# A change to a kernel

A Trainium2 kernel in raw Bass. Each change is traced through the code before it is run; then its result is given, and at the end why.

## The inputs

From the reference program:

~~~python
kernel_name = 'mk_macaron_d1_jaxref_r4_137a34'
_drawn_inputs = setup_inputs
def setup_inputs(seed: int=0):
    np.random.seed(seed)
    _w = jnp.asarray
    def _L0_attn_setup():
        import jax, jax.numpy as jnp
        import numpy as np
        B, N, C = (4, 1370, 256)
        H, DH = (16, C // 16)
        N_ROPE = 1369
        def _rotate_half(x):
            x1, x2 = jnp.split(x, 2, axis=-1)
            return jnp.concatenate([-x2, x1], axis=-1)
        def _rope_apply(x, sin, cos):
            return x * cos + _rotate_half(x) * sin
        key = jax.random.key(seed)
        ks = jax.random.split(key, 7)
        return {'x': jax.random.normal(ks[0], (B, N, C), dtype=jnp.float32), 'sin': jax.random.normal(ks[1], (N_ROPE, DH), dtype=jnp.float32), 'cos': jax.random.normal(ks[2], (N_ROPE, DH), dtype=jnp.float32), 'w_qkv': jax.random.normal(ks[3], (C, 3 * C), dtype=jnp.float32) * C ** (-0.5), 'b_qkv': jax.random.normal(ks[4], (3 * C,), dtype=jnp.float32) * 0.02, 'w_proj': jax.random.normal(ks[5], (C, C), dtype=jnp.float32) * C ** (-0.5), 'b_proj': jax.random.normal(ks[6], (C,), dtype=jnp.float32) * 0.02}
    _L0_attn_in = _L0_attn_setup()
    def _L0_ffn_setup():
        import jax, jax.numpy as jnp
        import numpy as np
        B, T, D, F_FF, E, TOP_K = (8, 512, 256, 1024, 8, 2)
        CAP_FACTOR = 1.25
        key = jax.random.key(seed)
        ks = jax.random.split(key, 7)
        s = 0.02
        return {'x': jax.random.normal(ks[0], (B, T, D), dtype=jnp.float32), 'w_router': jax.random.normal(ks[1], (D, E), dtype=jnp.float32) * s, 'b_router': jnp.zeros((E,), dtype=jnp.float32), 'w1': jax.random.normal(ks[2], (E, D, F_FF), dtype=jnp.float32) * s, 'b1': jnp.zeros((E, F_FF), dtype=jnp.float32), 'w2': jax.random.normal(ks[3], (E, F_FF, D), dtype=jnp.float32) * s, 'b2': jnp.zeros((E, D), dtype=jnp.float32)}
    _L0_ffn_in = _L0_ffn_setup()
    _d = {'L0_attn_x': _L0_attn_in['x'], 'L0_attn_sin': _L0_attn_in['sin'], 'L0_attn_cos': _L0_attn_in['cos'], 'L0_attn_w_qkv': _L0_attn_in['w_qkv'], 'L0_attn_b_qkv': _L0_attn_in['b_qkv'], 'L0_attn_w_proj': _L0_attn_in['w_proj'], 'L0_attn_b_proj': _L0_attn_in['b_proj'], 'L0_ffn_w_router': _L0_ffn_in['w_router'], 'L0_ffn_b_router': _L0_ffn_in['b_router'], 'L0_ffn_w1': _L0_ffn_in['w1'], 'L0_ffn_b1': _L0_ffn_in['b1'], 'L0_ffn_w2': _L0_ffn_in['w2'], 'L0_ffn_b2': _L0_ffn_in['b2']}
    _x0 = _d['L0_attn_x']
    _d['L0_attn_x'] = jax.random.normal(jax.random.fold_in(jax.random.key(seed), 1), (2, 2048, 256), dtype=_x0.dtype)
    del _x0
    return _d
def setup_inputs(seed=0):
    import zlib
    import numpy as np
    out = dict(_drawn_inputs(seed))
    spreads = {'L0_ffn_b_router': (0.0, 0.1), 'L0_ffn_b1': (0.0, 0.318), 'L0_ffn_b2': (0.0, 0.1)}
    factors = {}
    for name, (base, spread) in spreads.items():
        noise = np.random.default_rng([zlib.crc32(name.encode()), seed]).standard_normal(out[name].shape)
        drawn = base * np.exp(spread * noise) if base else spread * noise
        out[name] = jnp.asarray(drawn.astype(out[name].dtype))
    for name, factor in factors.items():
        out[name] = (out[name] * factor).astype(out[name].dtype)
    return out
~~~

## The kernel

This version passes the check below. Parts that the changes do not touch are left out, as marked.

~~~python
from contextlib import ExitStack
import concourse.bass as bass
from concourse import mybir
F32, F32R, BF16, I32 = mybir.dt.float32, mybir.dt.float32r, mybir.dt.bfloat16, mybir.dt.int32
ALU = mybir.AluOpType
ACT = mybir.ActivationFunctionType
AX = mybir.AxisListType
P = 128
B, T, D = 2, 2048, 256
N = B * T
KD = D // P
H, DH = 16, 16
# ... lines 13 to 20 left out
CHUNK = 512
CT = CHUNK // P
NCH = N // CHUNK
# ... lines 24 to 28 left out
KT = T // P
PARTS = 3
SPLIT = 6
QROWS = SPLIT * DH
MROWS = QROWS + PARTS
LEAD = 4
FT = 4
HT = P // DH
HH = CAP // 2
def wait(eng, sem, value):
    if not isinstance(value, int) or value > 0:
        eng.wait_ge(sem, value)
def hold(eng, sem, value, passed):
    if not isinstance(value, int) or value > 0:
# ... lines 43 to 46 left out
class Steps:
    def __init__(self, eng, sem):
        self.eng, self.sem, self.base, self.n = eng, sem, 0, 0
    def add(self, ins):
        ins.then_inc(self.sem, 1)
        self.n += 1
    def settle(self):
        self.eng.wait_ge(self.sem, self.base + self.n)
# ... lines 55 to 58 left out
def pair_loop(eng, steps, head, body, pairs):
    head()
    at = steps.n if steps else 0
    body(0, False)
    per = steps.n - at if steps else 0
    with eng.Fori(1, pairs - 1) as i:
# ... lines 65 to 70 left out
def build(nc, x, sin, cos, w_qkv, b_qkv, w_proj, b_proj, w_router, b_router, w1, b1, w2, b2, out):
# ... lines 72 to 86 left out
    with ctx:
# ... lines 88 to 93 left out
        before = sb(ctx, "before", [P, P], BF16)
# ... lines 95 to 122 left out
        def setup(scope):
# ... lines 124 to 135 left out
            def gpsimd(pool):
# ... lines 137 to 139 left out
                steps.settle()
# ... lines 141 to 145 left out
                steps.settle()
# ... lines 147 to 153 left out
                steps.settle()
# ... lines 155 to 291 left out
        def route(m, project, XR, start=None):
            tag = f"r{m}"
            with ExitStack() as scope:
# ... lines 295 to 337 left out
                def _(sp):
                    if not project:
# ... lines 340 to 346 left out
                        with sp.Fori(1, NCH // 2) as i:
# ... lines 348 to 357 left out
                    def load(i, q):
                        if not isinstance(i, int) or i > 0:
# ... lines 360 to 367 left out
                    def store(c):
                        sp.wait_ge(x_ready, c + 1)
                        sp.dma_start(resid[m][bass.ds(c * CHUNK, CHUNK), :].rearrange("(t p) d -> p t d", p=P),
                                     XR[:, bass.ds(c * CT, CT), :]).then_inc(x_stored, 16)
                        hold(sp, x_stored, 16 * (c + 1), passed[2])
# ... lines 373 to 375 left out
                    for q in range(2):
                        load(1, q)
                        store(q)
# ... lines 379 to 381 left out
                    with sp.Fori(2, NCH // 2) as i:
                        for q in range(2):
                            load(i, q)
                            store(2 * i + q - 2)
                    for c in (NCH - 2, NCH - 1):
                        store(c)
                @block.tensor
                def _(pe):
# ... lines 390 to 431 left out
                    pair_loop(pe, None, head, body, NCH // 2)
                @block.scalar
                def _(act):
# ... lines 435 to 452 left out
                    pair_loop(act, None, head, body, NCH // 2)
                @block.gpsimd
                def _(pool):
# ... lines 456 to 474 left out
                    pair_loop(pool, None, head, body, NCH // 2)
                    for q in range(2):
                        pool.wait_ge(scattered[q], 128 * (NCH // 2))
                    pool.wait_ge(spare_ready, 32)
                @block.vector
                def _(dve):
# ... lines 481 to 497 left out
                    def choose(c, q):
# ... lines 499 to 501 left out
                        steps.settle()
                        for k, src in enumerate((lg[q], l2[q])):
                            steps.add(nc.vector.tensor_reduce(out=top[q][:, k, :], in_=src[:], axis=AX.X, op=ALU.max))
                            steps.settle()
                            steps.add(nc.vector.tensor_tensor(out=eq[q][:, k], in0=src[:], in1=bc(top[q][:, k, :]), op=ALU.is_equal))
                            steps.settle()
                            steps.add(nc.vector.tensor_tensor(out=hit[:, k], in0=eq[q][:, k], in1=em8[:], op=ALU.mult))
                            steps.settle()
                            steps.add(nc.vector.tensor_reduce(out=em[q][:, k, :], in_=hit[:, k], axis=AX.X, op=ALU.min))
                            steps.settle()
                            steps.add(nc.vector.tensor_tensor(out=oh[q][:, k], in0=em8[:], in1=bc(em[q][:, k, :]), op=ALU.is_equal))
                            steps.settle()
                            if k == 0:
                                steps.add(nc.vector.scalar_tensor_tensor(out=l2[q][:], in0=oh[q][:, 0], scalar=-3e38,
                                                                         in1=lg[q][:], op0=ALU.mult, op1=ALU.add))
                                steps.settle()
# ... lines 518 to 521 left out
                    def place(c, q, n):
# ... lines 523 to 527 left out
                        steps.settle()
# ... lines 529 to 533 left out
                        steps.settle()
# ... lines 535 to 538 left out
                        steps.settle()
                        steps.add(nc.vector.tensor_tensor(out=off[:], in0=off[:], in1=trash[:, :, bass.ds(c * CT, CT)], op=ALU.subtract))
                        steps.add(nc.vector.tensor_tensor(out=gate[:, 1, :], in0=ex[q][:, :, NE], in1=gate[:, 0, :], op=ALU.mult))
                        steps.settle()
                        steps.add(nc.vector.tensor_tensor(out=off[:], in0=off[:], in1=keep[:], op=ALU.mult))
                        steps.add(nc.vector.tensor_tensor(out=gate[:], in0=gate[:], in1=keep[:], op=ALU.mult))
                        steps.settle()
# ... lines 546 to 548 left out
                        steps.settle()
                        steps.add(nc.vector.tensor_scalar(gsum[:, 0, :], gsum[:, 0, :], 1e-6, 2.0, ALU.max, ALU.mult))
                        steps.settle()
                        steps.add(nc.vector.reciprocal(gsum[:, 1, :], gsum[:, 0, :]))
                        steps.settle()
# ... lines 554 to 574 left out
                    def body(i, last):
                        for q in range(2):
# ... lines 577 to 586 left out
                            if project and isinstance(i, int) and c == 0:
                                dve.wait_ge(den_loaded, 16)
                                nc.vector.reciprocal(den[:], den[:]).then_inc(den_inv, 1)
                    pair_loop(dve, steps, head, body, NCH // 2)
        def experts(m):
            tag = f"e{m}"
            with ExitStack() as scope:
# ... lines 594 to 620 left out
                def _(sp):
# ... lines 622 to 634 left out
                    with sp.Fori(0, NE // 2 - 1) as i:
# ... lines 636 to 740 left out
                        dve.wait_ge(o_out, n + 1)
                        nc.vector.tensor_scalar(Y[q][:, j, :], y[:], XE[q][:, j, D:D + 1], None, ALU.mult).then_inc(y_made, 1)
                    def head():
                        low1(0, 0)
                        evacuate(0, 0)
                    def body(i, last):
                        for q in range(2):
                            e = 2 * i + q
                            for f in range(KF):
                                hidden(e, f)
                            if not (last and q):
                                evacuate(e + 1, 1 - q)
                            wait(dve, added, 16 * SLOT_TILES * (e - 1))
                            for j in range(SLOT_TILES):
                                result(e, q, j)
                                if j == 0 and not (last and q):
                                    low1(e + 1, 1 - q)
                    pair_loop(dve, None, head, body, NE // 2)
                    if prep:
                        prep.vector(dve)
                @block.gpsimd
                def _(pool):
                    if m == 0:
                        prep.gpsimd(pool)
                        pool.wait_ge(resid_ready[0], 64)
                    def low2(e, q):
                        pool.wait_ge(w2_hi, e + 1)
                        nc.gpsimd.tensor_tensor(out=W2s[1][:], in0=W2[q][:], in1=W2s[0][:], op=ALU.subtract).then_inc(w2_lo, 1)
                    def body(i, last):
                        for q in range(2):
                            e = 2 * i + q
                            low2(e, q)
                            wait(pool, added, 16 * SLOT_TILES * e)
                            for j in range(SLOT_TILES):
                                hold(pool, y_made, SLOT_TILES * e + j + 1, passed[1])
                                nc.gpsimd.indirect_dma_start(
                                    out=resid[m], out_offset=bass.IndirectOffsetOnAxis(ap=XE[q][:].bitcast(I32)[:, j, D + 1:D + 2], axis=0),
                                    in_=Y[q][:, j, :], in_offset=None, compute_op=ALU.add).then_inc(added, 16)
                    pair_loop(pool, None, lambda: None, body, NE // 2)
                    pool.wait_ge(added, 16 * SLOT_TILES * NE)
        def load_parts(sp, n, dq, dk, sm):
            for s in range(2):
                at = 0
                for part, copies in ((0, 3), (1, 2), (2, 1)):
                    rows = slice((s * SPLIT + at) * HALF, (s * SPLIT + at + copies) * HALF)
                    view = qk_parts.rearrange("(b w g a s h d) t -> w s b g h a d t", b=B, w=2, g=FT // 2, a=PARTS, s=2, h=HT)
                    at_head = (bass.ds(n // H, 1), bass.ds((n // HT) % 2, 1), bass.ds(n % HT, 1))
                    qs = view[(0, s) + at_head + (part,)].rearrange("b g h d t -> (b g h d) t")
                    ks = view[(1, s) + at_head + (slice(0, copies),)].rearrange("b g h a d t -> (b g h) a d t")
                    sp.dma_start(dq[rows, :], qs.unsqueeze(0).to_broadcast([copies, HALF, T])).then_inc(sm, 16)
                    sp.dma_start(dk[rows, :], ks[0]).then_inc(sm, 16)
                    at += copies
        def qkv(VA, XR, mq0, mk0, m_loaded):
            with ExitStack() as scope:
                nb = norm_buffers(scope, "q", XR)
                RING = 4
                LAG = 2
                ta = [sb(scope, f"ta{r}", [P, CHUNK]) for r in range(2)]
                tb = [sb(scope, f"tb{r}", [P, CHUNK]) for r in range(2)]
                tr = [sb(scope, f"tr{r}", [P, CHUNK]) for r in range(RING)]
                rem = [sb(scope, f"rem{r}", [P, CHUNK]) for r in range(RING)]
                spl = [sb(scope, f"spl{r}", [P, PARTS, CHUNK], BF16) for r in range(RING)]
                pQ = ps(scope, "pQ", [P, 2, CHUNK])
                pV = ps(scope, "pV", [P, 2, 2, D])
                steps_sem = sem("dve_stepsq")
                x_loaded = pair("x_loadedq")
                q_made, q_read, summed = sem("q_made"), sem("q_read"), sem("summed")
                hi, rem_made, mid, low = sem("hi"), sem("rem_made"), sem("mid"), sem("low")
                v_made, v_out = sem("v_made"), sem("v_out")
                stored = [sem(f"parts_stored{r}") for r in range(RING)]
                block = scope.enter_context(nc.Block())
                ITEMS = 2 * FT
                @block.sync
                def _(sp):
                    def load(c, q, n):
                        wait(sp, x_loaded[q], 16 * n)
                        sp.dma_start(XR[:, bass.ds(c * CT, CT), :],
                                     resid[0][bass.ds(c * CHUNK, CHUNK), :].rearrange("(t p) d -> p t d", p=P)).then_inc(x_loaded[q], 16)
                    for q in range(2):
                        load(q, q, 0)
# ... lines 821 to 828 stand in the diff
                            b, qc = i // 2, 2 * (i % 2) + q
# ... lines 830 to 838 stand in the diff
                def _(pe):
                    def turn(c, q):
                        norm_turn(pe, nb, c, q)
                    def body(i, last):
                        for q in range(2):
                            c = 2 * i + q
                            pe.wait_ge(nb.xT_ready, c + 1)
                            for f in range(FT):
                                if f == 3 and not (last and q):
                                    turn(c + 1, 1 - q)
                                wait(pe, q_read, FT * c + f - 1)
                                for k in range(KD):
                                    ins = nc.tensor.matmul(pQ[:, f % 2, :], wqk[:, k, f * P:(f + 1) * P], nb.xT[q][:, k, :],
                                                           start=(k == 0), stop=(k == KD - 1))
                                ins.then_inc(q_made, 1)
                                if f not in (1, 2):
                                    continue
                                g = f - 1
                                wait(pe, v_out, 2 * c + g - 1)
                                for j in range(2):
                                    for k in range(KD):
                                        t = 2 * g + j
                                        ins = nc.tensor.matmul(pV[:, g, j, :], nb.xT[q][:, k, t * P:(t + 1) * P], wv[:, k, :],
                                                               start=(k == 0), stop=(k == KD - 1))
                                ins.then_inc(v_made, 1)
                    pair_loop(pe, None, lambda: turn(0, 0), body, NCH // 2)
                @block.scalar
                def _(act):
                    def evacuate(c, q):
                        wait(act, q_made, FT * (c - 1))
                        norm_evacuate(act, nb, c, q)
                    def high(n, r, uses):
                        act.wait_ge(summed, n + 1)
                        wait(act, stored[r], 16 * uses)
                        nc.scalar.activation(spl[r][:, 0, :], tr[r][:], ACT.Copy).then_inc(hi, 1)
                    def middle(n, r):
                        act.wait_ge(rem_made, n + 1)
                        nc.scalar.activation(spl[r][:, 1, :], rem[r][:], ACT.Copy).then_inc(mid, 1)
                    def body(i, last):
                        for k in range(ITEMS):
                            n = ITEMS * i + k
                            if k % FT == 3 and not (last and k >= FT):
                                evacuate(2 * i + k // FT + 1, 1 - k // FT)
                            high(n, k % RING, 2 * i + k // RING)
                            if not (isinstance(i, int) and i == 0 and k < LAG):
                                middle(n - LAG, (k - LAG) % RING)
                    pair_loop(act, None, lambda: evacuate(0, 0), body, NCH // 2)
                    total = ITEMS * (NCH // 2)
                    for n in range(total - LAG, total):
                        middle(n, n % RING)
                @block.gpsimd
                def _(pool):
                    def add(n, k):
                        pool.wait_ge(q_read, n + 1)
                        wait(pool, rem_made, n - RING + 1)
                        nc.gpsimd.tensor_tensor(out=tr[k % RING][:], in0=ta[k % 2][:], in1=tb[k % 2][:], op=ALU.add).then_inc(summed, 1)
                    def lowest(n, r):
                        pool.wait_ge(mid, n + 1)
                        nc.gpsimd.tensor_tensor(out=spl[r][:, 2, :], in0=rem[r][:], in1=spl[r][:, 1, :], op=ALU.subtract).then_inc(low, 1)
                    def body(i, last):
                        for k in range(ITEMS):
                            n = ITEMS * i + k
                            if k % FT == 0 and not (last and k >= FT):
                                norm_rstd(pool, nb, 2 * i + k // FT + 1, 1 - k // FT)
                            add(n, k)
                            if not (isinstance(i, int) and i == 0 and k < LAG + 1):
                                lowest(n - LAG - 1, (k - LAG - 1) % RING)
                    pair_loop(pool, None, lambda: norm_rstd(pool, nb, 0, 0), body, NCH // 2)
                    total = ITEMS * (NCH // 2)
                    for n in range(total - LAG - 1, total):
                        lowest(n, n % RING)
                    pool.wait_ge(nb.normed, NCH)
                    pool.wait_ge(low, total)
                @block.vector
                def _(dve):
                    steps = Steps(dve, steps_sem)
                    def stats(c, q, n):
                        hold(dve, x_loaded[q], 16 * (n + 1), passed[0])
                        norm_stats(nb, steps, c, q)
                    def rope(n, k, qc):
# ... lines 919 to 938 left out
                    def body(i, last):
                        for k in range(ITEMS):
                            n = ITEMS * i + k
# ... lines 942 to 949 left out
                            if not (isinstance(i, int) and i == 0 and k < LAG):
# ... lines 951 to 956 left out
                    pair_loop(dve, steps, head, body, NCH // 2)
                    total = ITEMS * (NCH // 2)
                    for n in range(total - LAG, total):
                        remainder(n, n % RING)
                    dve.wait_ge(v_out, 2 * NCH)
        def attention(VA, XR, mq0, mk0, m_loaded):
            with ExitStack() as scope:
                mq = [mq0, sb(scope, "mq1", [QROWS, T], BF16)]
                mk = [mk0, sb(scope, "mk1", [QROWS, T], BF16)]
                eq = [sb(scope, f"eq{q}", [MROWS, T], BF16) for q in range(2)]
                ek = [sb(scope, f"ek{q}", [MROWS, T], BF16) for q in range(2)]
                RING = 4
                pt = [sb(scope, f"pt{r}", [P, T]) for r in range(RING)]
                vh = [sb(scope, f"vh{q}", [P, KT, 32]) for q in range(2)]
# ... lines 971 to 973 left out
                mp = sb(scope, "mp", [P, PARTS, 32], BF16)
# ... lines 975 to 981 left out
                inited = sem("inited")
# ... lines 983 to 995 left out
                def exists(h):
                    return not isinstance(h, int) or h < NH
                def run(eng, body, steps=None):
                    body(-1, 1)
                    if steps:
                        per0 = steps.n
                    body(0, 0)
                    if steps:
                        per = steps.n - per0
                    body(1, 1)
                    with eng.Fori(1, NH // 2 - 2) as i:
                        for q in range(2):
                            if steps:
                                steps.restart(per0 + (2 * i + q) * per)
                            body(2 * i + q, q)
                    for n in range(NH - 4, NH):
                        if steps:
                            steps.restart(per0 + n * per)
                        body(n, n % 2)
                @block.sync
                def _(sp):
                    def max_to_rows(h, q):
                        sp.wait_ge(m_turned, h + 1)
                        sp.dma_start(max_rows[q], mt[:].rearrange("p a i -> p (a i)")).then_inc(max_stored, 16)
                        sp.wait_ge(max_stored, 16 * (h + 1))
                        src = max_rows[q].rearrange("(b j) (a i) -> a j b i", b=4, a=PARTS)[:, 0:KT]
                        for a in range(PARTS):
                            sp.dma_start(eq[q][QROWS + a:QROWS + a + 1, :].rearrange("o (j b i) -> o j b i", j=KT, b=4),
                                         src[a:a + 1]).then_inc(m_rows[q], 16)
                    def body(n, q):
                        first = isinstance(n, int) and n < 0
                        if first:
                            load_parts(sp, 1, mq[1], mk[1], m_loaded[1])
                            load_parts(sp, 0, eq[0], ek[0], e_loaded[0])
                            for e in range(NE):
                                sp.dma_start(slots[e * CAP:(e + 1) * CAP, D:D + 2].rearrange("(p j) d -> p j d", p=P),
                                             meta[:]).then_inc(slots_ready, 16)
                        else:
                            if exists(n + 1):
                                wait(sp, scored, HALFS * n)
                                load_parts(sp, n + 1, eq[1 - q], ek[1 - q], e_loaded[1 - q])
                            if not (isinstance(n, int) and n == 0):
                                store(n - 1, 1 - q)
                        if isinstance(n, int) and n == NH - 4:
                            for r in range(2):
                                sp.wait_ge(o_stored[r], 16 * H // 2)
                            sp.dma_start(den[:], denominators(0)).then_inc(den_loaded, 16)
                        if isinstance(n, int) and n == NH - 2:
                            sp.wait_ge(den_inv, 1)
                            sp.dma_start(reciprocals(0), den[:]).then_inc(den_stored, 16)
                        if exists(n + 1):
                            max_to_rows(n + 1, 1 - q)
                            if exists(n + 3):
                                sp.wait_ge(m_reduced, MS * (n + 2))
                                load_parts(sp, n + 3, mq[1 - q], mk[1 - q], m_loaded[1 - q])
                    def store(h, q):
                        sp.wait_ge(o_out, h + 1)
                        sp.dma_start(attn[bass.ds(h * 32, 32), :].rearrange("r (j t) -> j r t", j=4), oe[q][:]).then_inc(o_stored[q], 16)
                    run(sp, body)
                    store(NH - 1, 1)
                    for q in range(2):
                        sp.wait_ge(o_stored[q], 16 * NH // 2)
                    sp.wait_ge(den_stored, 16)
                @block.tensor
                def _(pe):
                    def maxima(h, t, q, j0, j1):
                        if t == 0 and j0 == 0:
                            pe.wait_ge(m_loaded[q], 192 * ((h - q) // 2 + 1 if isinstance(h, int) else h // 2 + 1))
                        for j in range(j0, j1):
                            s = 4 * t + j
                            wait(pe, m_reduced, MS * h + (s - MB + 1 if s else 0))
                            nc.tensor.matmul(pM[:, s % MB, :], mq[q][:, t * P:(t + 1) * P], mk[q][:, j * CHUNK:(j + 1) * CHUNK],
                                             start=True, stop=True).then_inc(m_scored, 1)
                    def scores(n, u, g, q):
                        wait(pe, exped, HALFS * n + 2 * u + g - 1)
                        for j in range(2):
                            ins = nc.tensor.matmul(pS[:, g, j, :], ek[q][:, u * P:(u + 1) * P],
                                                   eq[q][:, (2 * g + j) * CHUNK:(2 * g + j + 1) * CHUNK], start=True, stop=True)
                        ins.then_inc(scored, 1)
                    def values(n, u, q):
                        pe.wait_ge(exped, HALFS * n + 2 * u + 2)
                        if u == 0:
                            pe.wait_ge(v_ready, n + 1)
                            wait(pe, o_out, n)
                        for j in range(4):
# ... lines 1081 to 1087 stand in the diff
                        real = not (isinstance(n, int) and n < 0)
                        for u in range(KT):
                            h, t = maxima_of(n, u)
                            mqq = 1 - q if t >= LEAD else q
# ... lines 1092 to 1097 stand in the diff
                            if exists(h):
                                maxima(h, t, mqq, 0, 2)
                            if real:
                                scores(n, u, 1, q)
                            if exists(h):
                                maxima(h, t, mqq, 2, 3)
                            if real and u:
                                values(n, u - 1, q)
                            elif real and not (isinstance(n, int) and n == 0):
                                values(n - 1, KT - 1, 1 - q)
                            if exists(h):
                                maxima(h, t, mqq, 3, 4)
                    run(pe, body)
                    values(NH - 1, KT - 1, 1)
                @block.scalar
                def _(act):
                    def evacuate(h, q, uses):
                        act.wait_ge(summed, KT * (h + 1))
                        wait(act, o_stored[q], 16 * uses)
                        nc.scalar.activation(oe[q][:], pO[:], ACT.Copy).then_inc(o_out, 1)
                    def body(n, q):
                        if isinstance(n, int) and n < 0:
                            return
                        for u in range(KT):
                            wait(act, summed, KT * n + u - RING + 1)
                            for g in range(2):
                                act.wait_ge(scored, HALFS * n + 2 * u + g + 1)
                                nc.scalar.activation(pt[u % RING][:, g * 1024:(g + 1) * 1024], pS[:, g], ACT.Exp,
                                                     scale=DH ** -0.5).then_inc(exped, 1)
                            if u == 0 and not (isinstance(n, int) and n == 0):
                                evacuate(n - 1, 1 - q, (n - 1) // 2)
                    run(act, body)
                    evacuate(NH - 1, 1, NH // 2 - 1)
                @block.vector
                def _(dve):
                    def reduce(h, t, q):
                        for j in range(4):
                            s = 4 * t + j
# ... lines 1136 to 1145 stand in the diff
                        for u in range(KT):
                            h, t = maxima_of(n, u)
                            if exists(h):
                                reduce(h, t, 1 - q if t >= LEAD else q)
                                if t == KT - 1:
                                    dve.wait_ge(m_reduced, MS * (h + 1))
                                    wait(dve, m_parted, h)
                                    nc.vector.tensor_reduce(out=mx[:], in_=mx4[1 - q][:], axis=AX.X, op=ALU.max).then_inc(m_done, 1)
                            if u == KT - 3 and exists(n + 1):
                                dve.wait_ge(m_parted, n + 2)
                                wait(dve, max_stored, 16 * (n + 1))
                                nc.vector.transpose(mt[:], mp[:]).then_inc(m_turned, 1)
                        if isinstance(n, int) and n == NH - 3:
                            dve.wait_ge(den_loaded, 16)
                            nc.vector.reciprocal(den[:], den[:]).then_inc(den_inv, 1)
                    run(dve, body)
                @block.gpsimd
                def _(pool):
                    steps = Steps(pool, pool_steps)
                    def split_maxima(h):
                        pool.wait_ge(m_done, h + 1)
                        hold(pool, m_turned, h, passed[1])
                        steps.add(nc.gpsimd.tensor_scalar(ma[:, 0], mx[:], -1.0, None, ALU.mult))
                        for a in range(2):
                            steps.settle_alone(passed[1])
                            steps.add(nc.gpsimd.tensor_copy(mp[:, a, 0:KT], ma[:, a]))
                            steps.settle()
# ... lines 1173 to 1178 stand in the diff
                            hold(pool, summed, KT * n, passed[1])
                            b = (n + 1) // H
                            h0 = ((n + 1) % H) * DH
                            src = VA[:, bass.ds(b * KT, KT), bass.ds(h0, DH)]
                            nc.gpsimd.tensor_copy(vh[1 - q][:, :, 0:DH], src).then_inc(v_ready, 1)
                            split_maxima(n + 1)
                        if not (isinstance(n, int) and n < 0):
                            xs = XR[:, bass.ds(n, 1), :].rearrange("p a d -> p (a d)")
                            nc.gpsimd.tensor_tensor(out=xs, in0=xs, in1=bp[:], op=ALU.add).then_inc(bias_added, 1)
                    run(pool, body, steps)
                    pool.wait_ge(bias_added, TILES)
        with ExitStack() as scope:
            XR = sb(scope, "XR0", [P, TILES, D])
            route(0, False, XR, setup(scope))
        experts(0)
        with ExitStack() as scope:
            XR = sb(scope, "XR1", [P, TILES, D])
            with ExitStack() as inner:
                VA = sb(inner, "VA", [P, TILES, D])
                mq0 = sb(inner, "mq0", [QROWS, T], BF16)
                mk0 = sb(inner, "mk0", [QROWS, T], BF16)
                m_loaded = pair("m_loaded")
                qkv(VA, XR, mq0, mk0, m_loaded)
                attention(VA, XR, mq0, mk0, m_loaded)
            route(1, True, XR)
        experts(1)
_INS = ["L0_attn_x", "L0_attn_sin", "L0_attn_cos", "L0_attn_w_qkv", "L0_attn_b_qkv", "L0_attn_w_proj", "L0_attn_b_proj",
        "L0_ffn_w_router", "L0_ffn_b_router", "L0_ffn_w1", "L0_ffn_b1", "L0_ffn_w2", "L0_ffn_b2"]
def kernel(**inputs):
    import numpy as np
    import concourse.bacc as bacc
    from concourse.bass_utils import run_bass_kernel_spmd
    shapes = {"L0_attn_x": (N, D), "L0_attn_b_qkv": (1, 3 * D), "L0_attn_b_proj": (1, D), "L0_ffn_b_router": (1, NE),
              "L0_ffn_w1": (NE * D, FF), "L0_ffn_w2": (NE * FF, D)}
    nc = bacc.Bacc("TRN2", target_bir_lowering=False, num_devices=1)
    arrays, args = {}, []
    for name in _INS:
        a = np.ascontiguousarray(inputs[name])
        a = a.reshape(shapes.get(name, a.shape))
        arrays[name] = a
        args.append(nc.dram_tensor(name, a.shape, mybir.dt.from_np(a.dtype), kind="ExternalInput").ap())
    out = nc.dram_tensor("out", (N + CAP, D), F32, kind="ExternalOutput").ap()
    build(nc, *args, out)
    r = run_bass_kernel_spmd(nc, [arrays], core_ids=[0])
    return r.results[0]["out"][:N].reshape(B, T, D)
~~~

## The check

Each version is built for the chip and then run in the instruction-level simulator with its race detector on. The run must end, and the outputs must be finite and agree with the reference within bounds. A version can fail by a data race, a semaphore race, a deadlock, NaN or inf, wrong values, a read of memory that it has not written, or a refusal by the build. The simulator fills memory that was never written with NaN and refuses most reads of bytes that still belong to an earlier tile.

## Change 1, to the kernel above

~~~diff
--- before.py
+++ after.py
@@ -821,8 +821,8 @@
                     with sp.Fori(1, NCH // 2) as i:
                         for q in range(2):
                             load(2 * i + q, q, i)
-                    with sp.Fori(0, NCH // 2) as i:
-                        for k in range(ITEMS):
+                    def store(i, k0, k1):
+                        for k in range(k0, k1):
                             q, f = divmod(k, FT)
                             sp.wait_ge(low, ITEMS * i + k + 1)
                             sp.wait_ge(mid, ITEMS * i + k + 1)
@@ -830,9 +830,12 @@
                             base = (b * FT + f) * PARTS * P
                             dst = qk_parts[bass.ds(base, PARTS * P), bass.ds(qc * CHUNK, CHUNK)].rearrange("(a p) t -> p a t", a=PARTS)
                             sp.dma_start(dst, spl[k % RING][:]).then_inc(stored[k % RING], 16)
+                    with sp.Fori(0, NCH // 2 - 1) as i:
+                        store(i, 0, ITEMS)
                     for r in range(RING):
                         sp.wait_ge(stored[r], 16 * (ITEMS // RING) * (NCH // 2 - 1))
                     load_parts(sp, 0, mq0, mk0, m_loaded[0])
+                    store(NCH // 2 - 1, 0, ITEMS)
                     for r in range(RING):
                         sp.wait_ge(stored[r], 16 * (ITEMS // RING) * (NCH // 2))
                 @block.tensor
@@ -1081,7 +1084,6 @@
                             ins = nc.tensor.matmul(pO[32 * j:32 * (j + 1), :], vh[q][:, u, :], pt[u % RING][:, j * CHUNK:(j + 1) * CHUNK],
                                                    start=(u == 0), stop=(u == KT - 1))
                         ins.then_inc(summed, 1)
-                    pe.wait_ge(inited, 1)
                     for t in range(LEAD):
                         maxima(0, t, 0, 0, 4)
                     def body(n, q):
@@ -1092,6 +1094,8 @@
                             if real:
                                 if u == 0:
                                     half = n // 2
+                                    if isinstance(n, int) and n == 0:
+                                        pe.wait_ge(inited, 1)
                                     pe.wait_ge(e_loaded[q], 192 * (half + 1))
                                     pe.wait_ge(m_rows[q], 48 * (half + 1))
                                 scores(n, u, 0, q)
@@ -1136,10 +1140,6 @@
                             dve.wait_ge(m_scored, MS * h + s + 1)
                             nc.vector.tensor_reduce(out=mx4[q][:, t, j:j + 1], in_=pM[:, s % MB, :], axis=AX.X,
                                                     op=ALU.max).then_inc(m_reduced, 1)
-                    for q in range(2):
-                        nc.vector.memset(vh[q][:], 1.0)
-                        nc.vector.memset(ek[q][QROWS:MROWS, :], 1.0)
-                    nc.vector.memset(mp[:], 0.0).then_inc(inited, 1)
                     for t in range(LEAD):
                         reduce(0, t, 0)
                     def body(n, q):
@@ -1173,6 +1173,12 @@
                             steps.add(nc.gpsimd.tensor_tensor(out=ma[:, a + 1], in0=ma[:, a], in1=mp[:, a, 0:KT], op=ALU.subtract))
                         steps.settle_alone(passed[1])
                         nc.gpsimd.tensor_copy(mp[:, 2, 0:KT], ma[:, 2]).then_inc(m_parted, 1)
+                    for q in range(2):
+                        steps.add(nc.gpsimd.memset(ek[q][QROWS:MROWS, :], 1.0))
+                        steps.settle()
+                        steps.add(nc.gpsimd.memset(vh[q][:], 1.0))
+                        steps.settle()
+                    nc.gpsimd.memset(mp[:], 0.0).then_inc(inited, 1)
                     pool.wait_ge(inited, 1)
                     def body(n, q):
                         if exists(n + 1):
~~~

### Trace

1. Hunks, in the diff's order.
   - qkv `sync`: the store loop becomes `store(i, k0, k1)`. A Fori covers i = 0 to NCH//2-2, then come the `stored` waits, `load_parts` into mq0/mk0, and `store(NCH // 2 - 1, 0, ITEMS)`. It touches `spl`, `qk_parts`, `stored[r]`, `low`, `mid` and `m_loaded[0]`.
   - attention `tensor`: `pe.wait_ge(inited, 1)` leaves the place before the first maxima.
   - The same wait reappears in body at n == 0, u == 0, before `scores`.
   - attention `vector`: the memsets of vh, ek rows 96 to 98 and mp are removed, with the `inited` increment.
   - attention `gpsimd`: the same memsets appear on Pool; four are counted on `pool_steps`, and the mp one increments `inited`.

2. Loop split. N = 4096, NCH = 8, ITEMS = 8, RING = 4. The Fori runs i = 0, 1, 2; the tail call has i = 3. At i = 0, k = 0 the wait is `low` >= 1; at i = 2, k = 7 it is 24; the tail runs 25 to 32. All 32 stores remain, each once, in order. With integer i = 3, `b, qc = i // 2, 2 * (i % 2) + q` gives b = 1 and qc = 2 or 3, so the address expression works on plain integers. The name `store` is local to this sync function.

3. Does `load_parts(0)` now read parts not yet written? It selects batch `n // H` = 0. Batch 0 is written by i = 0 and 1 over qc = 0 to 3, the whole T. Before it, SP waits `stored[r] >= 16 * (ITEMS // RING) * (NCH // 2 - 1)` = 96 for each r. Each ring slot has two stores per i, so 96 is all six stores of i = 0 to 2. The Trainium skill's DMA page states that the full count means the data has landed. The i = 3 stores then have base (4 + f)·384, in batch 1's rows, while the load reads batch 0's rows, so whichever finishes first does not matter.

4. Can the early wait starve the stores? The `stored` waits need only stores already issued. On ScalarE, `high` waits `stored[r]` at 16·(2i + k//RING): for i = 3 that is 96 and 112. The 96 is met by i = 2; the 112 by the first half of the tail, which SP issues after queueing the loads. The loads wait on no ScalarE result. There is no cycle.

5. Can two different stores fill one `stored[r]` count? The next store on a slot waits for `low`, which needs `mid` and the `hi` write of that slot, and `high` waits for the preceding store's count before overwriting. One store per semaphore is in flight at a time. The SP wait at 96 is met only by the six completed uses, and the last one, 128, by all eight.

6. The scope end. `load_parts` may still be in flight when qkv closes, but mq0 and mk0 are opened outside it in `inner`. Twelve DMAs add 192 to `m_loaded[0]`. The final `stored` wait still precedes the freeing of `spl`.

7. PE without its early `inited` wait: does the first maxima need anything it covered? `maxima(0, t, 0, 0, 4)` reads only mq[0] and mk[0] and writes pM. It begins with a wait for `m_loaded[0]` at 192, and the `m_reduced` waits govern pM reuse. None of vh, ek or mp is an operand. VectorE's `reduce(0, t, 0)` reads pM after `m_scored` and writes mx4, so it needs no memset either.

8. PE in body. body(-1) has `real` false, so no scores or values. At n = 0, u = 0, the added wait sits ahead of `scores(n, u, 0, q)`, the first reader of ek rows 96:99. For n = 1 ek[1] is read by the same PE queue after that wait has passed; Pool memset both q before `inited` rises. The register loop covers n from 2 on, so `isinstance(n, int)` skipping it there is harmless.

9. Is `inited` a signal for all five memsets, given that Pool's eight cores do not line up between instructions? The Trainium skill's GPSIMD page says consecutive Pool instructions are no barrier. Here each of the first four is followed by `steps.settle()`, so all 128 partitions are complete before the next. The fifth, mp, increments `inited` itself, and `pool.wait_ge(inited, 1)` follows. At that wait all are done, and PE's single wait on the one increment covers the same set.

10. vh ordering. body(-1, 1) copies V into `vh[1 - q][:, :, 0:DH]`, that is vh[0], columns 0 to 15, after the wait in step 9. It increments `v_ready`; `values` waits `v_ready >= n + 1` before reading all 32 columns. Columns 16 to 31 hold ones from the memset, ordered through Pool. body(0) fills vh[1] likewise.

11. mp ordering moves engines: VectorE used to write it and now only reads it. Pool writes columns 0:KT of the three parts in `split_maxima`, after the memset completed. `nc.vector.transpose(mt[:], mp[:])` follows `dve.wait_ge(m_parted, n + 2)`, 1 at n = -1. `m_parted` comes from the last copy into mp in `split_maxima`, itself after the Pool wait on `inited`, so the zero columns are written and ordered too. Does Pool wait for VectorE in a way that now loops? `m_done` needs maxima and reductions, neither of which waits on `inited`. No cycle arises.

12. ek against the loads. `load_parts(sp, 0, eq[0], ek[0], ...)` can run beside the memset. Its rows are (s·6 + at)·HALF upward. HALF's definition is left out, but the view's 128-row group of two halves, eight heads and d rows makes d = 8, so the rows end at 96. The memset begins at QROWS = 96. The bytes are disjoint.

13. Step counts on Pool. `steps.n` is 4 before `run`. After body(-1), `per0 = steps.n` includes those four, and `per` is the difference over body(0). The restart values `per0 + (2 * i + q) * per` therefore shift by four along with the semaphore. For i = 1, q = 0 that is per0 + 2·per, exactly the completed count after bodies 0 and 1. The bodies of `restart` and `settle_alone` are left out; the argument passed remains the true count. `settle` in the new loop waits 1, 2, 3, 4 with one instruction outstanding each time.

14. Legality. All three buffers are made with `sb`, so Pool touches no PSUM. The ek slice starts at partition 96 with three partitions; the value 1.0 is exact in bf16. Buffer sizes do not change. For earlier tenants of these bytes, the sync engine's waits and Pool's `low` wait close the qkv work before attention.

15. Weighing. No fault has appeared. The riskiest new access is PE's read of ek rows 96 to 98, now written by Pool; it is closed by `pe.wait_ge(inited, 1)` before the first scores together with the settles before the mp memset. The earlier `load_parts` is closed by the `stored` wait at 96 and the batch split. The forecast is that the version passes, with remaining doubt in the unseen helper bodies.

Verdict before the run: it passes the check (chance of passing: 92 in 100).

### Result

The version passed the check.

## Why change 1 passed

A near version failed with a data race:

~~~text
RaceCondition: Serialization hazard (Pool instruction with Q7 core 6 writing SBUF partitions 96-111 then Pool instruction with Q7 core 0 writing SBUF partitions 96-111): the earlier instruction is Pool instruction #240 and engine Pool is only synchronized with Pool instructions through #239 when the current instruction issues; two Q7 cores both reading, or both writing, the same 16 SBUF partitions at the same time can corrupt data and hang the Pool engine (seen on trn2 hardware). Make the Pool engine wait for the earlier instruction's completion before it issues the current one.
Earlier instruction:
[cut]
~~~

From that version to this one:

~~~diff
--- before.py
+++ after.py
@@ -1175,6 +1175,8 @@
                         nc.gpsimd.tensor_copy(mp[:, 2, 0:KT], ma[:, 2]).then_inc(m_parted, 1)
                     for q in range(2):
-                        nc.gpsimd.memset(vh[q][:], 1.0)
-                        nc.gpsimd.memset(ek[q][QROWS:MROWS, :], 1.0)
+                        steps.add(nc.gpsimd.memset(ek[q][QROWS:MROWS, :], 1.0))
+                        steps.settle()
+                        steps.add(nc.gpsimd.memset(vh[q][:], 1.0))
+                        steps.settle()
                     nc.gpsimd.memset(mp[:], 0.0).then_inc(inited, 1)
                     pool.wait_ge(inited, 1)
~~~

The easiest place to break was the group of initial memsets that moved to Pool. `vh` is `[P, KT, 32]`, so its memset starts at partition 0 and core 6 writes partitions 96-111. The slice `ek[q][QROWS:MROWS, :]` starts at 96, so core 0 writes its three rows. Two different cores thus write the same 16-partition group in adjacent Pool instructions, although the tensors are different.

The near version issued the `vh` memset and then the `ek` memset with no wait. Its message reports core 6 and then core 0 writing partitions 96-111, with Pool synchronized only through #239 while #240 was the earlier write. The message as printed does not name the pair, but among these memsets only the `ek` ones start at partition 96, and in that version each follows a `vh` memset directly, so core 6 before core 0 means `vh` and then `ek`.

The rule comes from the message: Pool must wait for the earlier instruction before issuing the current one. The GPSIMD page agrees that consecutive Pool instructions are not a barrier between cores.

Here every one of the four `ek` and `vh` memsets is added to `steps` and followed by `steps.settle()`, so each `ek` memset is separated from every neighbouring `vh` memset. The last settle also precedes the `mp` memset, and `pool.wait_ge(inited, 1)` follows that one. Before the change these memsets were on VectorE, where this Q7 hazard does not arise. A chip run is not run.

The trace in hindsight. Step 9 decided the case: it named the missing barrier between Pool's cores and closed it with the settle after each of the first four memsets. It reached the protecting line but asked only whether `inited` covers all five; it did not name the shift of cores caused by the start at partition 96. Recounts hold: `stored` waits of 96 and 112, twelve loads making 192, four counted memsets before `run`. Step 12 rested on the left-out HALF, inferring d = 8 and an end at row 96; step 13 rested on the left-out `restart` and `settle_alone`. The pass found no fault in either in the simulator.

To carry over. When memsets move to GPSIMD, compare the start partitions of neighbouring instructions: if a different start makes different Q7 cores write the same 16 partitions, Pool must wait for the earlier one's completion before issuing the next, even when the tensors differ.
